# A change to a kernel

A Trainium2 kernel in Tile. Each change is traced through the code before it is run; then its result is given, and at the end why.

## The inputs

The reference program's inputs, by name, type and shape:

~~~text
x: float32 [16, 1024, 64]
adj: int32 [1024, 1024]
L0_gnn_W: float32 [64, 64]
L0_gnn_a: float32 [128, 1]
L1_gnn_w0: float32 [1, 1]
L1_gnn_b0: float32 [1]
L1_gnn_wa: float32 [64]
L1_gnn_ba: float32 [64]
L2_gnn_W: float32 [64, 64]
L2_gnn_a: float32 [128, 1]
L3_gnn_Wh: float32 [4, 64, 64]
L3_gnn_bh: float32 [4, 64]
L3_gnn_Wo: float32 [64, 256]
L3_gnn_bo: float32 [64]
L3_gnn_gamma: float32 [64]
L3_gnn_beta: float32 [64]
~~~

## The kernel

This version passes the check below. Parts that the changes do not touch are left out, as marked.

~~~python
from contextlib import ExitStack
import concourse.bass as bass
import concourse.tile as tile
from concourse import bass_isa, mybir
from concourse.masks import make_identity
from concourse._compat import with_exitstack
F32 = mybir.dt.float32
F32R = mybir.dt.float32r
BF16 = mybir.dt.bfloat16
I32 = mybir.dt.int32
AF = mybir.ActivationFunctionType
ALU = mybir.AluOpType
# ... lines 13 to 43 left out
):
    nc = tc.nc
    B, N, D = x.shape
# ... lines 47 to 49 left out
    NP = HD // P
    GB = 4
    NG = B // GB
    HALF = N // 2
# ... lines 54 to 62 left out
    for g in range(NG):
        t = xpool.tile([P, GB, C, D], F32, tag=f"x{g}", name=f"x{g}")
        xg.append(t)
# ... lines 66 to 81 left out
    def transposed(dst, src, rows, cols):
        pt = ps_t.tile([P, HALF], F32, tag="t", name="wt")
        nc.tensor.transpose(pt[:cols, :rows], src, ident[:rows, :rows])
        nc.vector.tensor_copy(dst, pt[:cols, :rows])
# ... lines 86 to 104 left out
    def normalized(y, dst, n, sq):
# ... lines 106 to 110 left out
        nc.vector.tensor_tensor(sq, y, y, ALU.mult)
        vs = small.tile([P, n], F32, tag="ln_vs", name="ln_vs")
        nc.vector.tensor_reduce(vs, sq, AX.X, ALU.add)
# ... lines 114 to 120 left out
    def features_on_partitions(pool, b):
        pt = ps_s.tile([P, N], F32, tag="s", name=f"pxT_{b}")
# ... lines 123 to 125 left out
        nc.scalar.copy(xT, pt[:D, :])
        return xT
    waiting = []
    def behind(step):
        waiting.append(step)
        while len(waiting) > LAG:
            waiting.pop(0)()
    def drain():
        while waiting:
            waiting.pop(0)()
# ... lines 136 to 142 left out
    def times_values(pool, e, values, dst):
        eT = pool.tile([P, C, P], F32, tag="eT", name="eT")
        for h in range(2):
# ... lines 146 to 149 left out
            if h == 0:
                nc.scalar.copy(eT[:, h * CH : (h + 1) * CH, :], pt)
# ... lines 152 to 155 left out
    def gat_layer(pool, b, w, w2, masks, name):
        xT = features_on_partitions(pool, b)
        pk = ps_s.tile([P, N], F32, tag="s", name=f"pk_{name}_{b}")
        for h in range(2):
            cols = slice(h * HALF, (h + 1) * HALF)
            nc.tensor.matmul(pk[:, cols], w2, xT[:, cols], start=True, stop=True)
# ... lines 162 to 182 left out
        def product(ic, e):
            if ic == 0:
                held["o"] = ps_a.tile([P, C, D], F32, tag="acc", name=f"o_{name}_{b}")
            times_values(pool, e, lambda k: hw[:, k, :D], held["o"][:, ic, :])
            if ic == C - 1:
                finish(held["o"])
# ... lines 189 to 201 left out
        for ic in range(C):
            e = scores(ic)
            behind(lambda ic=ic, e=e: product(ic, e))
# ... lines 205 to 207 left out
    with tc.tile_pool(name="gT", bufs=1) as gtp:
        gT = gtp.tile([P, C, N], F32, tag="gT", name="gT")
        with tc.tile_pool(name="l0m", bufs=1) as l0m, tc.tile_pool(name="stage", bufs=2) as stage, tc.tile_pool(
            name="l0", bufs=2
        ) as l0:
# ... lines 213 to 216 left out
            for c in range(C):
# ... lines 218 to 222 left out
                masks0.append(m0.rearrange("p k q -> p (k q)"))
# ... lines 224 to 234 left out
            for c in range(C):
# ... lines 236 to 238 left out
                for h in range(2):
# ... lines 240 to 243 left out
                    nc.scalar.copy(gT[:, h * CH : (h + 1) * CH, c * P : (c + 1) * P], pt)
            empty = l1c.tile([P, C], F32, tag="empty", name="empty")
            nc.vector.tensor_scalar(empty, deg, 0.0, None, ALU.is_equal)
            drain()
# ... lines 248 to 254 left out
        with tc.tile_pool(name="l1", bufs=1) as l1:
            for g in range(NG):
# ... lines 257 to 320 left out
                sq = l1.tile([P, GB * C, D], F32, tag="z", name=f"sq{g}")
                normalized(
# ... lines 323 to 325 left out
                    sq,
                )
    with tc.tile_pool(name="l2", bufs=2) as l2:
# ... lines 329 to 331 left out
        drain()
# ... lines 333 to 348 left out
    l3 = ctx.enter_context(tc.tile_pool(name="l3", bufs=2))
    zs = {}
    def heads(b):
        xT = features_on_partitions(l3, b)
        hT = l3.tile([P, NP, N], F32, tag="hT", name=f"hT_{b}")
        for n in range(NP):
            ph = ps_s.tile([P, N], F32, tag="s", name=f"phT_{b}_{n}")
            for h in range(2):
                cols = slice(h * HALF, (h + 1) * HALF)
                nc.tensor.matmul(
                    ph[:, cols], whT[:, n * P : (n + 1) * P], xT[:, cols], start=True, stop=True
                )
            nc.scalar.copy(hT[:, n, :], ph)
# ... lines 362 to 373 left out
        def scores(n, ic):
            ss = [ps_s.tile([P, N], F32, tag="s", name="s") for _ in range(2)]
            for h in range(2):
                cols = slice(h * HALF, (h + 1) * HALF)
                for i, s in enumerate(ss):
                    rows = slice(i * D, (i + 1) * D)
                    nc.tensor.matmul(
                        s[:, cols], hT[rows, n, ic * P : (ic + 1) * P], hT[rows, n, cols],
# ... lines 382 to 386 left out
            es = []
            for i, s in enumerate(ss):
                e = l3.tile([P, N], F32, tag="e", name="e", bufs=6)
                row_exp(l3, s, masks[ic], e, total[:, ic % CH, i : i + 1])
                es.append(e)
            return es
        def product(n, ic, es):
            if ic % CH == 0:
                held["o"] = ps_a.tile([P, CH, 2, D], F32, tag="acc", name=f"o_{b}_{n}_{ic}")
            o = held["o"]
            for i, e in enumerate(es):
                at = (2 * n + i) * D
                times_values(l3, e, lambda k: hv[:, k, at : at + D], o[:, ic % CH, i, :])
            if ic % CH == CH - 1:
                finish(n, ic // CH, o, held.pop(("total", n, ic // CH)))
# ... lines 402 to 412 left out
        for n in range(NP):
            for ic in range(C):
                es = scores(n, ic)
                behind(lambda n=n, ic=ic, es=es: product(n, ic, es))
    def head_out(b):
        z = zs.pop(b)
        zT = l3.tile([P, NP, N], F32, tag="zT", name=f"zT_{b}", bufs=1)
        for n in range(NP):
            for q in range(2):
# ... lines 422 to 426 left out
                nc.scalar.copy(
# ... lines 428 to 430 left out
        for h in range(2):
            cols = slice(h * HALF, (h + 1) * HALF)
            for n in range(NP):
                nc.tensor.matmul(
                    ph[:D, cols], woT[:, n, :], zT[:, n, cols], start=(n == 0), stop=(n == NP - 1)
# ... lines 436 to 449 left out
        def scores(ic):
            s = ps_s.tile([P, N], F32, tag="s", name="s")
            for h in range(2):
                cols = slice(h * HALF, (h + 1) * HALF)
                nc.tensor.matmul(
                    s[:, cols], h2T[:, ic * P : (ic + 1) * P], h2T[:, cols], start=True, stop=True
# ... lines 456 to 459 left out
        def product(ic, e):
            if ic == 0:
                held["o"] = ps_a.tile([P, C, D], F32, tag="acc", name=f"o2_{b}")
            times_values(l3, e, lambda k: h2[:, k, :], held["o"][:, ic, :])
            if ic == C - 1:
                finish(held["o"])
# ... lines 466 to 480 left out
        for ic in range(C):
            e = scores(ic)
            behind(lambda ic=ic, e=e: product(ic, e))
# ... lines 484 to 487 left out
    drain()
    head_out(B - 1)
    drain()
# ... lines 491 to 512 left out
):
    nc = tc.nc
    B, N, D = x.shape
# ... lines 516 to 518 left out
    NP = HD // P
    GB = 4
    NG = B // GB
    HALF = N // 2
# ... lines 523 to 531 left out
    for g in range(NG):
        t = xpool.tile([P, C, GB, D], F32, tag=f"x{g}", name=f"x{g}")
        xg.append(t)
# ... lines 535 to 555 left out
    def transposed(dst, src, rows, cols):
        pt = ps_t.tile([P, HALF], F32, tag="t", name="wt")
        nc.tensor.transpose(pt[:cols, :rows], src, ident[:rows, :rows])
        nc.vector.tensor_copy(dst, pt[:cols, :rows])
# ... lines 560 to 563 left out
    def centred(y, n, sq):
# ... lines 565 to 569 left out
        nc.vector.tensor_tensor(sq, y, y, ALU.mult)
        vs = small.tile([P, n], F32, tag="ln_vs", name="ln_vs")
        nc.vector.tensor_reduce(vs, sq, AX.X, ALU.add)
# ... lines 573 to 577 left out
    def normalized(y, dst, n, sq):
        rstd = centred(y, n, sq)
# ... lines 580 to 604 left out
    waiting = []
    def behind(step, lag):
        waiting.append(step)
        while len(waiting) > lag:
            waiting.pop(0)()
    def drain():
        while waiting:
            waiting.pop(0)()
# ... lines 613 to 615 left out
    def load_adj(stage):
        tiles = []
        for c in range(C):
            tiles.append(stage.tile([P, N], I32, tag="adj", name=f"adj{c}", bufs=4))
            nc.sync.dma_start(tiles[c], adj_v[c])
        return tiles
    def adjacency(stage, a_sb, c):
# ... lines 623 to 627 left out
        pt = ps_t.tile([P, C, P], BF16, tag="t", name="paT")
        for k in range(C):
            nc.tensor.transpose(pt[:, k, :], gr_v[:, k, :], ident16)
        (nc.scalar.copy if c % 2 else nc.vector.tensor_copy)(aT[:, :, c * P : (c + 1) * P], pt)
    checks = []
    def gat_weights(W, a, name, zero_mean, queue):
# ... lines 634 to 639 left out
        checks.append((s12, sums))
# ... lines 641 to 645 left out
    def gat_setup(w, name, zero_mean):
# ... lines 647 to 656 left out
        for i in range(2):
            rows = slice(i * D, (i + 1) * D)
            nc.vector.tensor_copy(w4[rows, i : i + 1], wa[rows, 0:1])
            nc.vector.tensor_copy(w4[rows, 2 + i : 3 + i], wa[rows, 1:2])
        if zero_mean:
            less = const.tile([P, P], F32, tag=f"{name}_less", name=f"{name}_less")
            nc.vector.tensor_copy(less, ident)
            for i in range(2):
                rows = slice(i * D, (i + 1) * D)
# ... lines 666 to 674 left out
        else:
            w_out = wd
            for r in range(4):
                rows = slice(r * 32, (r + 1) * 32)
                nc.vector.tensor_copy(ind[rows, r % 2 : r % 2 + 1], ident[rows, r * 32 : r * 32 + 1])
        w["out"] = w_out
    def gat_layer(w, name, zero_mean, extra, first):
# ... lines 682 to 689 left out
        def prep_x(b, h):
# ... lines 691 to 695 left out
            nc.scalar.copy(xT[b][:, h * HALF : (h + 1) * HALF], pt.rearrange("p j q -> p (j q)"))
# ... lines 697 to 724 left out
        def prep_G(b, h):
# ... lines 726 to 728 left out
            cols = slice(h * HALF, (h + 1) * HALF)
            for i in range(2):
                rows = slice(i * D, (i + 1) * D)
                nc.tensor.matmul(pg[:, i, :], w1[rows, :], xT[b][rows, cols], start=True, stop=True)
            nc.scalar.activation(G[b][:, :, cols], pg, AF.Exp, bias=pq[b][2], scale=1.0 - ALPHA)
        def prep_v(b):
# ... lines 735 to 738 left out
            if zero_mean:
                nc.scalar.copy(v[:, :, F], p)
            else:
                only[b] = ring[b % 3]
                nc.scalar.copy(only[b][:, :, 0], p)
            vals[b] = v
        def attention(b):
            held = {}
            def unit(k):
# ... lines 748 to 753 left out
            def product(k, e):
                if k == 0:
                    held["y"] = ps_a.tile([P, HALF], F32, tag="acc", name=f"y_{name}_{b}")
                    if not zero_mean:
                        held["t"] = ps_u.tile([P, HALF], F32, tag="u", name=f"u_{name}_{b}")
                for h in range(2):
                    nc.tensor.matmul(
                        held["y"][h * D : (h + 1) * D, :], vals[b][:, k, :], e[:, h * HALF : (h + 1) * HALF],
                        start=(k == 0), stop=(k == C - 1),
                    )
                if not zero_mean:
                    if k % 2 == 0:
                        held["e"] = e
                    else:
                        for r in range(4):
                            kk, ee = (k - 1, held["e"]) if r < 2 else (k, e)
                            h = r % 2
                            nc.tensor.matmul(
                                held["t"][r * 32 : (r + 1) * 32, :], only[b][:, kk, :],
                                ee[:, h * HALF : (h + 1) * HALF], start=(kk < 2), stop=(kk >= C - 2),
                            )
            def evict():
                y = ep.tile([P, HALF], F32, tag="y", name=f"yT_{name}_{b}")
                nc.scalar.copy(y, held["y"])
                t = y
                if not zero_mean:
                    t = pool.tile([P, HALF], F32, tag="ysum", name=f"ysum_{name}_{b}")
                    nc.scalar.copy(t, held["t"])
                held["s"] = (y, t)
            def project():
# ... lines 784 to 788 left out
                for j in range(CH):
                    for h, po in enumerate(pos):
                        rows = slice(h * D, (h + 1) * D)
# ... lines 792 to 827 left out
            def store():
                rows = slice(b % 2 * C, (b % 2 + 1) * C)
                scaled(xb(b), held["m"], [t[:, rows] for t in stats[b // 2]["n"]], range(C))
            return unit, product, [evict, project, divide, residual, norm, shift, store]
        slots = {}
        def at(t, k, task):
            slots.setdefault((t, k), []).append(task)
# ... lines 835 to 840 left out
        for b in range(0, B, 2):
            chain = [(lambda b=b, h=h: prep_x(b, h), -2, h) for h in range(2)]
            chain += [(lambda b=b: prep_s(b), -2, 2), (lambda b=b: prep_top(b), -2, 3)]
            chain += [(lambda b=b: prep_p(b), -1, 1)]
            chain += [(lambda b=b, h=h: prep_G(b, h), -1, 2 + h) for h in range(2)]
            chain += [(lambda b=b: prep_v(b), -1, 4), (lambda b=b: prep_v(b + 1), 0, 4)]
            for task, t, k in chain:
                if b + t < 0:
                    ahead.append(task)
# ... lines 850 to 855 left out
        for t in range(B + 1):
            for k in range(C):
                if t < B:
                    unit, product, _ = work[t]
                    e = unit(k)
                    behind(lambda product=product, k=k, e=e: product(k, e), LAG)
                elif t == B and k == 0:
                    drain()
                if t < B or (t == B and k < 3):
                    for task in slots.get((t, k), []):
                        task()
        return [task for t in range(B, B + 3) for k in range(C) for task in slots.get((t, k), []) if (t, k) >= (B, 3)]
# ... lines 868 to 873 left out
    def layer3_weights(pool):
# ... lines 875 to 880 left out
            )
        wo = pool.tile([D, HD], F32, tag="wo", name="wo", bufs=1)
        nc.sync.dma_start(wo, L3_Wo)
        bhr = pool.tile([1, HD], F32, tag="bhr", name="bhr", bufs=1)
        nc.sync.dma_start(bhr, L3_bh.rearrange("h d -> (h d)").unsqueeze(0))
        less = pool.tile([D, 2, D], F32, tag="less", name="less", bufs=1)
        last = pool.tile([1, 2, D], F32, tag="last", name="last", bufs=1)
        def setup():
            for n in range(NP):
                transposed(whT[:, n * P : (n + 1) * P], wl[:, n].rearrange("p i c -> p (i c)"), P, P)
            for n in range(NP):
                transposed(woT[:, n, :], wo[:, n * P : (n + 1) * P], D, P)
            nc.vector.memset(last, 0.0)
            for i in range(2):
                nc.vector.tensor_scalar(less[:, i, :], ident[:D, :D], ident[:D, D - 1 : D], None, ALU.subtract)
                nc.vector.memset(last[:, i, D - 1 : D], 1.0)
            pw = ps_t.tile([P, HALF], F32, tag="t", name="pw")
            nc.tensor.matmul(pw[:, :HD], less.rearrange("c i d -> c (i d)"), whT[:D, :], start=True, stop=False)
            nc.tensor.matmul(pw[:, :HD], last.rearrange("c i d -> c (i d)"), bhr, start=False, stop=True)
            nc.vector.memset(wb, 0.0)
            for n in range(NP):
                for i in range(2):
                    rows = slice(i * D, (i + 1) * D)
                    at = (2 * n + i) * D
                    nc.vector.tensor_copy(wb[rows, n, i * D : (i + 1) * D], pw[rows, at : at + D])
                    nc.vector.tensor_copy(wb[rows, n, P + i : P + i + 1], ident[rows, (i + 1) * D - 1 : (i + 1) * D])
            nc.vector.memset(pair_ones, 0.0)
            for i in range(2):
                nc.vector.memset(pair_ones[i * D : (i + 1) * D, i : i + 1], 1.0)
        return setup
    def nodes_adj(c):
        a_sb = l3.tile([P, N], I32, tag="e", name=f"adj3_{c}", bufs=8)
        nc.sync.dma_start(a_sb, adj_v[c])
        def convert():
            nc.vector.tensor_scalar(
                aN[:, c, :].rearrange("p (k q) -> p k q", q=P), a_sb.rearrange("p (q k) -> p k q", k=C),
                0.0, None, ALU.is_gt,
            )
            own = aN[:, c, c * P : (c + 1) * P]
            nc.vector.tensor_tensor(own, own, ident16, ALU.max)
        return convert
    xT2, hTs, shifts, vals, zs = {}, {}, {}, {}, {}
    def shift_of(key, sq):
        pn = ps_t.tile([P, HALF], F32, tag="t", name="pn")
        n = sq.shape[1] // P
        for c in range(n):
            nc.tensor.matmul(
                pn[:, 2 * c : 2 * c + 2], sq[:, c * P : (c + 1) * P], pair_ones, start=True, stop=True
            )
        top = small.tile([P, 1], F32, tag="top", name="top")
        nc.vector.tensor_reduce(top, pn[:, : 2 * n], AX.X, ALU.max)
        gtop = small.tile([P, 1], F32, tag="gtop", name="gtop")
        nc.gpsimd.partition_all_reduce(gtop, top, P, bass_isa.ReduceOp.max)
        sh = small.tile([P, 1], F32, tag="shift", name="shift", bufs=6)
        nc.vector.tensor_scalar(sh, gtop, -1.0, HEADROOM, ALU.mult, ALU.add)
        shifts[key] = sh
    def prep_x(b, h):
        pt = ps_t.tile([P, CH, P], F32, tag="t", name="pxT")
        for j in range(CH):
            c = h * CH + j
            nc.tensor.transpose(pt[:, j, :], x_pair(b, c), ident)
        if h == 0:
            xT2[b] = l3a.tile([P, N], F32, tag="xT", name=f"xT_{b}", bufs=1)
        nc.scalar.copy(xT2[b][:, h * HALF : (h + 1) * HALF], pt.rearrange("p j q -> p (j q)"))
    def prep_v(b):
        v = l3a.tile([P, C, D], F32, tag="vals", name=f"vals_{b}")
        nc.gpsimd.tensor_copy(v[:, :, : D - 1], xb(b)[:, :, : D - 1])
        nc.gpsimd.memset(v[:, :, D - 1 : D], 1.0)
        vals[b] = v
    def prep_h(b, n, h):
        pts = [ps_t.tile([P, HALF], F32, tag="t", name="phT") for _ in range(2)]
        cols = slice(h * HALF, (h + 1) * HALF)
        for i, pt in enumerate(pts):
            rows = slice(i * D, (i + 1) * D)
            nc.tensor.matmul(
                pt, whT[rows, n * P : (n + 1) * P], xT2[b][rows, cols], start=True, stop=True
            )
        for i, pt in enumerate(pts):
            if h == 0:
                hTs[b + i, n] = (
# ... lines 961 to 969 stand in the diff
            s = ps_s.tile([P, 2, HALF], F32, tag="s", name="s")
            hT = hTs[b, n][0]
            cols = slice(h * HALF, (h + 1) * HALF)
            for i in range(2):
                rows = slice(i * D, (i + 1) * D)
                nc.tensor.matmul(
                    s[:, i, :], hT[rows, k * P : (k + 1) * P], hT[rows, cols], start=True, stop=True
                )
            e = l3.tile([P, 2, HALF], F32, tag="e", name="e", bufs=8)
            nc.scalar.activation(e, s, AF.Exp, bias=shifts[b, n])
            nc.vector.tensor_tensor(e, e, bc_mid(aT[:, k, cols], 2), ALU.mult)
            return e
        def product(k, h, e):
            if k == 0:
                held[h] = ps_h.tile([P, HALF], F32, tag="acc", name=f"y_{b}_{n}_{h}")
            for i in range(2):
                nc.tensor.matmul(
                    held[h][i * D : (i + 1) * D, :], vals[b][:, k, :], e[:, i, :],
                    start=(k == 0), stop=(k == C - 1),
                )
            if k == C - 1:
                if h == 0:
                    held["y"] = l3.tile([P, N], F32, tag="y", name=f"yT_{b}_{n}")
                nc.scalar.copy(held["y"][:, h * HALF : (h + 1) * HALF], held[h])
        def project(c0, c1):
            if n == 0 and c0 == 0:
                zs[b] = l3.tile([P, C, HD], F32, tag="z", name=f"z_{b}", bufs=1)
            m = c1 - c0
            pt = ps_t.tile([P, HALF], F32, tag="t", name="po")
            o = pt[:, : m * (P + 2)].rearrange("p (c f) -> p c f", c=m)
            for c in range(c0, c1):
                nc.tensor.matmul(
                    o[:, c - c0, :], held["y"][:, c * P : (c + 1) * P], wb[:, n, :],
                    start=True, stop=True,
                )
            total = sums[:, b, 2 * n : 2 * n + 2, c0:c1].rearrange("p i c -> p c i")
            nc.vector.tensor_copy(total, o[:, :, P : P + 2])
            rt = small.tile([P, 3, 2], F32, tag="rt3", name="rt3")
            nc.vector.reciprocal(rt[:, :m, :], o[:, :, P : P + 2])
            v = l3.tile([P, 3, P], F32, tag="v3", name="v3")
            for i in range(2):
                nc.vector.tensor_tensor(
                    v[:, :m, i * D : (i + 1) * D], o[:, :, i * D : (i + 1) * D],
                    bc_last(rt[:, :m, i], D), ALU.mult,
                )
            leaky(zs[b][:, c0:c1, n * P : (n + 1) * P], v[:, :m, :])
        def unit(k, h):
            return [scores(k + j, h) for j in range(2)]
        def products(k, h, es):
            for j, e in enumerate(es):
                product(k + j, h, e)
        units = [(lambda k=k, h=h: unit(k, h), lambda es, k=k, h=h: products(k, h, es))
                 for h in range(2) for k in range(0, C, 2)]
        return units, project
    def prep_out(b):
        st = {}
        def z_T(n, q):
            if n == 0 and q == 0:
                st["zT"] = l3.tile([P, NP, N], F32, tag="zT", name=f"zT_{b}", bufs=1)
            pt = ps_t.tile([P, CH, P], F32, tag="t", name="pzT")
            for j in range(CH):
                nc.tensor.transpose(pt[:, j, :], zs[b][:, q * CH + j, n * P : (n + 1) * P], ident)
            nc.scalar.copy(
                st["zT"][:, n, q * HALF : (q + 1) * HALF], pt.rearrange("p c q -> p (c q)")
            )
        def h_2T():
            hT = l3.tile([P, 2, HALF], F32, tag="h2T", name=f"h2T_{b}", bufs=1)
            sq = l3.tile([P, HALF], BF16, tag="h2sq", name=f"h2sq_{b}", bufs=1)
            hTs[b] = hT, sq
            pt = ps_t.tile([P, HALF], F32, tag="t", name="ph2T")
            for n in range(NP):
                for h in range(2):
                    nc.tensor.matmul(
                        pt[h * D : (h + 1) * D, :], woT[:, n], st["zT"][:, n, h * HALF : (h + 1) * HALF],
                        start=(n == 0), stop=(n == NP - 1),
                    )
            nc.vector.tensor_copy(hT[:, 0, :], pt)
            nc.scalar.activation(sq, pt, AF.Square)
            nc.scalar.copy(hT[:D, 1, :], pt[D:, :])
            nc.vector.tensor_copy(hT[D:, 1, :], pt[:D, :])
        def h_2v():
            v = l3.tile([P, C, D], F32, tag="h2v", name=f"h2v_{b}", bufs=1)
            pt = ps_t.tile([P, C, D], F32, tag="t", name="ph2v")
            for c in range(C):
                nc.tensor.transpose(pt[:, c, :], hTs[b][0][:D, c // CH, c % CH * P : (c % CH + 1) * P], ident[:D, :D])
# ... lines 1055 to 1057 left out
    def head_out(b):
        held = {}
        def scores(k):
            s = ps_s.tile([P, 2, HALF], F32, tag="s", name="s")
            hT = hTs[b][0]
            for i in range(2):
                rows = slice(i * D, (i + 1) * D)
                nc.tensor.matmul(
                    s[:, i, :], hT[rows, (i + k // CH) % 2, k % CH * P : (k % CH + 1) * P], hT[rows, 0, :],
# ... lines 1067 to 1075 left out
        def unit(k):
# ... lines 1077 to 1079 left out
        def add_up(k):
            for j, e in enumerate(held.pop(k)):
# ... lines 1082 to 1086 left out
        def products(k, es):
            if k == 0:
                held["o"] = ps_h.tile([P, HALF], F32, tag="acc2", name=f"y2_{b}")
            for j, e in enumerate(es):
# ... lines 1091 to 1095 left out
            if k == C - 2:
                y = ep.tile([P, HALF], F32, tag="y", name=f"y2T_{b}")
                nc.scalar.copy(y, held["o"])
# ... lines 1099 to 1130 left out
        units = [
            (lambda k=k: unit(k), lambda es, k=k: products(k, es), lambda k=k: add_up(k))
            for k in range(0, C, 2)
        ]
        return units, [gather, layer, residual, finish]
# ... lines 1136 to 1141 left out
    ) as ps_u, tc.tile_pool(name="gat0", bufs=2, reuse_waits="tile") as gp:
        later = {}
        def first(ahead):
            with tc.tile_pool(name="stage", bufs=2, reuse_waits="tile") as stage:
# ... lines 1146 to 1167 left out
    with tc.tile_pool(name="l1", bufs=2, reuse_waits="tile") as l1, tc.tile_pool(
        name="ps_l", bufs=2, space=bass.MemoryType.PSUM, reuse_waits="tile"
    ) as ps_l:
# ... lines 1171 to 1174 left out
        def prep_l1(g):
# ... lines 1176 to 1187 left out
                ts[q], rs[q] = t, r
            def exponents(q):
                t, r = ts[q], rs[q]
                top = small.tile([P, 1], F32, tag="top1", name="top1")
                nc.vector.tensor_scalar(t, r, wa, None, ALU.mult, ALU.max, accum_out=top)
                nc.vector.tensor_tensor(top, top, ba, ALU.add)
                down = small.tile([P, 1], F32, tag="down1", name="down1")
                nc.vector.scalar_tensor_tensor(down, ba, HEADROOM, top, ALU.add, ALU.subtract)
                nc.scalar.activation(t, r, AF.Exp, bias=down, scale=wa)
                nc.vector.tensor_tensor(r, r, t, ALU.mult)
            def halves(q, k):
                if q == 0 and k == 0:
                    his[g] = l1.tile([P, C, 2, 2, P], F32R, tag="hi", name=f"hi{g}")
                    los[g] = l1.tile([P, C, 2, 2, P], F32R, tag="lo", name=f"lo{g}")
                src = (rs, ts)[k][q]
                pe = ps_l.tile([P, C, P], F32, tag="l", name="pe")
                for c in range(C):
                    nc.tensor.transpose(pe[:, c, :], src[:, c * P : (c + 1) * P], ident)
                hi, lo = his[g][:, :, q, k, :], los[g][:, :, q, k, :]
                nc.scalar.copy(hi, pe)
                nc.vector.tensor_tensor(lo, pe, hi.bitcast(F32), ALU.subtract)
            exps = [lambda q=q: exponents(q) for q in range(2)]
            ends = [lambda q=q, k=k: halves(q, k) for q in range(2) for k in range(2)]
            return [
                [lambda: softplus(0)], [lambda: softplus(1)], [exps[0]], [exps[1], ends[0]],
                [ends[1]], [ends[2]], [ends[3]], [],
            ]
        def product_l1(g, ic):
            po = ps_a.tile([P, 2, 2, P], F32, tag="acc", name=f"po{g}_{ic}")
            for k in range(C):
                for e in (his[g], los[g]):
                    nc.tensor.matmul(
                        po.rearrange("p q k f -> p (q k f)"), aR[:, k, ic * P : (ic + 1) * P],
                        e[:, k].rearrange("p q k f -> p (q k f)"),
                        start=(k == 0 and e is his[g]), stop=(k == C - 1 and e is los[g]),
                    )
            return po
        def average(g, ic, po, st):
            r = l1.tile([P, 2, P], F32, tag="r1", name="r1")
            nc.vector.reciprocal(r, po[:, :, 1, :])
            nc.vector.tensor_tensor(r, po[:, :, 0, :], r, ALU.mult)
            y = xg[g][:, ic]
            yf = y.rearrange("p b d -> p (b d)")
            nc.vector.tensor_tensor(yf, r.rearrange("p q f -> p (q f)"), yf, ALU.add)
            for b in range(GB):
                nc.vector.bn_stats(st[:, ic * GB + b, :], y[:, b, :])
        for i, todo in enumerate(prep_l1(0)):
            for task in todo + ending[i : i + 1] * (i < 3):
                task()
        last = ending[3:]
        for g in range(NG):
            ahead = prep_l1(g + 1) if g + 1 < NG else [[] for _ in range(C)]
            st = l1.tile([P, C * GB, 6], F32, tag="st1", name=f"st{g}")
            for ic in range(C):
                po = product_l1(g, ic)
                average(g, ic, po, st)
                for task in ahead[ic] + last[ic : ic + 1]:
                    task()
            y = xg[g].rearrange("p c b d -> p (c b) d")
            mo = {}
            def shift(mo=mo, end=moments(st)):
                mo["n"] = end()
            def rows(c, y=y, mo=mo):
                scaled(y, y, mo["n"], range(c * 8, c * 8 + 8))
            last = [shift] + [lambda c=c, rows=rows: rows(c) for c in range(C * GB // 8)]
    l3a = ctx.enter_context(tc.tile_pool(name="l3a", bufs=2, side="right", reuse_waits="tile"))
    slots, mids = {}, {}
    work = [[heads(b, n) for n in range(NP)] for b in range(B)]
    outs = [(prep_out(b), head_out(b)) for b in range(B)]
    LAST = 20
    E = B - 1
    def at(b, j, task, where=slots):
        where.setdefault((b, j), []).append(task)
    for c in range(C):
        convert = {}
        at(0, c, lambda c=c, convert=convert: convert.update(go=nodes_adj(c)))
        at(0, c + 2, lambda convert=convert: convert["go"]())
    for b in range(B):
        z_T, h_2T, h_2v = outs[b][0]
        gather, layer, residual, finish = outs[b][1][1]
# ... lines 1268 to 1288 stand in the diff
    ahead = []
# ... lines 1290 to 1301 stand in the diff
            if b + t < 0:
                ahead.append(task)
            else:
                at(b + t, j, task, where)
# ... lines 1306 to 1312 stand in the diff
        def first(ahead):
            for task in ahead:
                task()
        ending = gat_layer(later["w2"], "l2", True, extra, first)
    for j, task in zip((0, 1, 2, 4, 5, 6), ending):
        at(0, j, task)
    for c in range(C):
        own = aT[:, c, c * P : (c + 1) * P]
        nc.vector.tensor_tensor(own, own, ident16, ALU.max)
    early.close()
    l3 = ctx.enter_context(tc.tile_pool(name="l3", bufs=2, reuse_waits="tile"))
    ps_h = ctx.enter_context(tc.tile_pool(name="ps_h", bufs=1, space=bass.MemoryType.PSUM, reuse_waits="tile"))
    ps_s = ctx.enter_context(tc.tile_pool(name="ps_s", bufs=2, space=bass.MemoryType.PSUM, reuse_waits="tile"))
    aN = l3.tile([P, C, N], BF16, tag="aN", name="aN", bufs=1)
    def tasks(where, b, j):
        for task in where.get((b, j), []):
            task()
    for b in range(B):
# ... lines 1331 to 1337 stand in the diff
            if unit:
# ... lines 1339 to 1346 stand in the diff
    drain()
    for j in range(LAST + 4, LAST + 8):
        tasks(slots, E, j)
    ok = []
    def check(ap, op, bound):
        t = small.tile([P, ap.shape[1]], F32, tag=f"ok{len(ok)}", name="ok", bufs=1)
        nc.vector.tensor_scalar(t, ap, bound, None, op)
        r = flags[:, len(ok) : len(ok) + 1]
        nc.vector.tensor_reduce(r, t, AX.X, ALU.min)
        ok.append(r)
    flags = small.tile([P, 8], F32, tag="flags", name="flags", bufs=1)
    nc.vector.memset(flags, 1.0)
    check(adj_low, ALU.is_le, 0.0)
    for s12, s in checks:
        check(s12.rearrange("p b c f -> p (b c f)"), ALU.is_ge, -MOST_SCORE)
        check(s12.rearrange("p b c f -> p (b c f)"), ALU.is_le, MOST_SCORE)
        check(s.rearrange("p b c -> p (b c)"), ALU.is_ge, LEAST_SUM)
    check(sums.rearrange("p b h c -> p (b h c)"), ALU.is_ge, LEAST_SUM)
    least = small.tile([P, 1], F32, tag="least", name="least")
    nc.vector.tensor_reduce(least, flags, AX.X, ALU.min)
    pl = ps_t.tile([P, HALF], F32, tag="t", name="pl")
    nc.tensor.transpose(pl[:1, :P], least, ident)
    least1 = small.tile([1, 1], F32, tag="least1", name="least1")
    nc.vector.tensor_reduce(least1, pl[:1, :P], AX.X, ALU.min)
    nc.vector.tensor_scalar(redo, least1, -1.0, 1.0, ALU.mult, ALU.add)
def kernel_body(tc, *args):
    nc = tc.nc
    with tc.tile_pool(name="flag", bufs=1) as fp:
        redo = fp.tile([1, 1], I32, tag="redo", name="redo")
        fast_path(tc, redo, *args)
        again = nc.values_load(redo[0:1, 0:1], min_val=0, max_val=1)
        with tc.If(again == 1):
            general_path(tc, *args)
_INS = [
    "x", "adj", "L0_gnn_W", "L0_gnn_a", "L1_gnn_w0", "L1_gnn_b0", "L1_gnn_wa", "L1_gnn_ba",
    "L2_gnn_W", "L2_gnn_a", "L3_gnn_Wh", "L3_gnn_bh", "L3_gnn_Wo", "L3_gnn_bo",
    "L3_gnn_gamma", "L3_gnn_beta",
]
_OUTS = [((16, 1024, 64), "float32")]
def kernel(**inputs):
    import numpy as _np
    import concourse.bacc as _bacc
    import concourse.tile as _tile
    from concourse import mybir as _mybir
    from concourse.bass_utils import run_bass_kernel_spmd as _run
    nc = _bacc.Bacc("TRN2", target_bir_lowering=False, num_devices=1)
    arrays, args = {}, []
    for name in _INS:
        a = _np.ascontiguousarray(inputs[name])
        arrays[f"in_{name}_dram"] = a
        args.append(nc.dram_tensor(f"in_{name}_dram", a.shape, _mybir.dt.from_np(a.dtype), kind="ExternalInput").ap())
    for i, (shape, dtype) in enumerate(_OUTS):
        dt = _mybir.dt.from_np(_np.dtype(dtype))
        args.append(nc.dram_tensor(f"out_{i}_dram", shape, dt, kind="ExternalOutput").ap())
    with _tile.TileContext(nc) as tc:
        kernel_body(tc, *args)
    r = _run(nc, [arrays], core_ids=[0])
    got = tuple(r.results[0][f"out_{i}_dram"] for i in range(len(_OUTS)))
    return got[0]
~~~

## The check

Each version is built for the chip and then run in the instruction-level simulator with its race detector on. The run must end, and the outputs must be finite and agree with the reference within bounds. A version can fail by a data race, a semaphore race, a deadlock, NaN or inf, wrong values, a read of memory that it has not written, or a refusal by the build. The simulator fills memory that was never written with NaN and refuses most reads of bytes that still belong to an earlier tile. Tile gives a tile its slot at its first write; tiles of one tag take their slots in the order in which the code first writes them, while other ready work may be reordered; a deadlock over slots is found when the kernel is built.

## Change 1, to the kernel above

~~~diff
--- before.py
+++ after.py
@@ -961,9 +961,12 @@
                     l3a.tile([P, N], F32, tag="hT", name=f"hT_{b + i}_{n}", bufs=4),
                     l3a.tile([P, N], BF16, tag="hsq", name=f"hsq_{b + i}_{n}", bufs=2),
                 )
+            nc.scalar.copy(hTs[b + i, n][0][:, cols], pt)
+    def prep_sq(b, n, h):
+        cols = slice(h * HALF, (h + 1) * HALF)
+        for i in range(2):
             hT, sq = hTs[b + i, n]
-            nc.scalar.copy(hT[:, cols], pt)
-            nc.scalar.activation(sq[:, cols], pt, AF.Square)
+            nc.scalar.activation(sq[:, cols], hT[:, cols], AF.Square)
     def heads(b, n):
         held = {}
         def scores(k, h):
@@ -1268,21 +1271,21 @@
         parts = [
             lambda p=work[b][n][1], c=c: p(c, min(c + 3, C)) for n in range(NP) for c in range(0, C, 3)
         ]
-        chain = [(parts[0], 0, 6), (parts[1], 0, 9), (parts[2], 0, 10)]
+        chain = [(parts[0], 0, 6), (parts[1], 0, 10), (parts[2], 0, 11)]
         chain += [(lambda q=q, z_T=z_T: z_T(0, q), 0, 12 + q) for q in range(2)]
         rest = parts[3:] + [lambda q=q, z_T=z_T: z_T(1, q) for q in range(2)]
         rest.append(h_2T)
         rest += [lambda b=b: shift_of(b, hTs[b][1]), h_2v]
         if b < E:
-            places = ((0, 16), (1, 1), (1, 2), (1, 2), (1, 3), (1, 4), (1, 5), (1, 6))
+            places = ((0, 16), (1, 2), (1, 3), (1, 3), (1, 4), (1, 5), (1, 6), (1, 7))
         else:
             places = ((0, 14), (0, 17), (0, 17), (0, 18), (0, 18), (0, 19), (0, 19), (0, 19))
         order = (0, 1, 3, 2, 4, 5, 6, 7) if b < E else range(8)
         chain += [(rest[i], *places[i]) for i in order]
         if b < E - 1:
-            places = ((1, 19), (2, 0), (2, 7), (2, 12))
+            places = ((2, 1), (2, 2), (2, 8), (2, 13))
         else:
-            places = [(E - b, LAST + 4 * (b + 1 - E) + i) for i in range(4)]
+            places = [(E - b, LAST + 2 + 2 * (b + 1 - E) + i) for i in range(4)]
         chain += [(task, *p) for task, p in zip((gather, layer, residual, finish), places)]
         for task, t, j in chain:
             at(b + t, j, task)
@@ -1290,12 +1293,14 @@
     for b in range(0, B, 2):
         for t, j, task, where in (
             (-1, 5, lambda b=b: prep_x(b, 0), slots), (-1, 7, lambda b=b: prep_x(b, 1), slots),
-            (-1, 11, lambda b=b: prep_h(b, 0, 0), mids), (-1, 14, lambda b=b: prep_h(b, 0, 1), mids),
+            (-1, 11, lambda b=b: prep_h(b, 0, 0), mids), (-1, 12, lambda b=b: prep_sq(b, 0, 0), slots),
+            (-1, 14, lambda b=b: prep_h(b, 0, 1), mids), (-1, 15, lambda b=b: prep_sq(b, 0, 1), slots),
             (-1, 13, lambda b=b: prep_v(b), slots),
             (-1, 17, lambda b=b: shift_of((b, 0), hTs[b, 0][1]), slots),
             (-1, 18, lambda b=b: shift_of((b + 1, 0), hTs[b + 1, 0][1]), slots),
-            (0, 3, lambda b=b: prep_h(b, 1, 0), mids), (0, 5, lambda b=b: prep_h(b, 1, 1), mids),
-            (0, 7, lambda b=b: shift_of((b, 1), hTs[b, 1][1]), slots),
+            (0, 0, lambda b=b: prep_h(b, 1, 0), mids), (0, 1, lambda b=b: prep_sq(b, 1, 0), slots),
+            (0, 4, lambda b=b: prep_h(b, 1, 1), mids), (0, 5, lambda b=b: prep_sq(b, 1, 1), slots),
+            (0, 6, lambda b=b: shift_of((b, 1), hTs[b, 1][1]), slots),
             (0, 11, lambda b=b: shift_of((b + 1, 1), hTs[b + 1, 1][1]), slots),
             (0, 10, lambda b=b: prep_v(b + 1), slots),
         ):
@@ -1306,7 +1311,7 @@
     with tc.tile_pool(name="ps_g", bufs=1, space=bass.MemoryType.PSUM, reuse_waits="tile") as ps_g, tc.tile_pool(
         name="gat2", bufs=2, reuse_waits="tile"
     ) as gp:
-        places = ((15, 0), (15, 1), (15, 3), (15, 4), (15, 5), (15, 6), (15, 7))
+        places = [(15, j) for j in (0, 1, 2, 3, 3, 4, 5, 6, 7)]
         extra = {p: [task] for p, task in zip(places, ahead)}
         for p, task in zip(((0, 1), (0, 3), (0, 7), (1, 3), (1, 7)), last):
             extra.setdefault(p, []).append(task)
@@ -1331,7 +1336,7 @@
         units = [(*u, None) for u in work[b][0][0] + work[b][1][0]]
         outer = outs[b - 1][1][0] if b else [None] * 4
         for i, unit in enumerate(outer):
-            units.insert(8 + 3 * i if b < E else 16 + i, unit)
+            units.insert(9 + 3 * i if b < E else 16 + i, unit)
         if b == E:
             units += outs[b][1][0]
         for j, unit in enumerate(units):
@@ -1339,8 +1344,9 @@
                 es = unit[0]()
             tasks(mids, b, j)
             if unit:
-                drain()
-                behind(lambda product=unit[1], es=es: product(es), 1)
+                while len(waiting) > 1:
+                    waiting.pop(0)()
+                waiting.append(lambda product=unit[1], es=es: product(es))
                 if unit[2]:
                     unit[2]()
             tasks(slots, b, j)
~~~

### Trace

1. The diff, hunk by hunk.
 - Hunk 1: `prep_h` keeps only the ScalarE copy into `hT`. New `prep_sq` squares `hT[:, cols]` into `sq[:, cols]` (tags `hT` bufs 4, `hsq` bufs 2).
 - Hunk 2: `project`, `z_T`, `h_2T`, `shift_of`, `h_2v` and the end tasks move to later or other slots (tags `y`, `z`, `zT`, `h2T`, `h2v`).
 - Hunk 3: two `prep_sq` tasks are added for each of t = -1 and t = 0, and `prep_h` and `shift_of` for n = 1 move.
 - Hunk 4: `places` for the layer-2 phase grows from 7 entries to 9.
 - Hunk 5: outer units are inserted at 9 + 3i instead of 8 + 3i.
 - Hunk 6: products lag two units instead of one (tag `e` bufs 8).

2. Hunk 1, operands. `nc.scalar.activation(sq[:, cols], hT[:, cols], AF.Square)` reads SBUF F32 and writes SBUF BF16. ScalarE can read and write SBUF, and the partition range is all 128. `hT[:, cols]` is written by `nc.scalar.copy(hTs[b + i, n][0][:, cols], pt)` in `prep_h` of the same b, n, h. Both names come from `hTs[b + i, n]`, set when h == 0. The operand is legal; what remains is whether each `prep_sq` is called after its `prep_h`, and called at all.

3. Hunk 6, the lag. At a real unit, entries are popped until one remains and the new one is appended. Unit 0 leaves [0], unit 1 leaves [0, 1], unit 2 pops 0 and leaves [1, 2]. So real unit m runs product m-2. Does tag `e` overrun? At b = 0, j < 8, each step writes two e tiles and one `adj3` tile: indices 3j, 3j+1, 3j+2.
 - Index 3j reuses 3j-8, the second e of unit j-3, read by the product run at j-1.
 - Index 3j+1 reuses `adj3` of j-3, converted at slot j-1.
 - Index 3j+2 reuses the first e of j-2, whose product runs at j before `tasks(slots, b, j)`.
 Without adj tiles, the six live e tiles of three head units fit eight slots. No blocked slot here.

4. Hunks 2 and 5, `project`. n = 0, h = 0 ends with unit 3, whose product runs at j = 5; parts[0] is at 6. h = 1 ends with unit 7: its product runs at j = 9 when that unit is real, and at j = 10 for b = 0 where j = 9 is `None`. parts[1] moved to 10, after the product in that step.
 For n = 1 and b < E, head units 8 to 15 sit at j = 8, 10, 11, 13, 14, 16, 17, 19. Unit 11 at j = 13 has its product at 15, or at 16 for b = 0; parts[3] is at 16. Unit 15 at j = 19 has its product at (b+1, 1); parts[4] is at (1, 2). For b = E, unit 11's product is at 13 and parts[3] at 14; unit 15's is at 17 and parts[4] at 17. All reads of `held["y"]` follow its copies.

5. Hunk 2, the output chain. For b < E-1 the last outer unit is at j = 18 of b+1, its product at (b+2, 0), and `gather` is at (2, 1). For b = E-1 the outer units are at 16 to 19 of E, the last product is at 21, and `gather` at 22. For b = E `drain()` precedes 24, where its `gather` runs. `finish` lands at 25 and 27, inside `range(LAST + 4, LAST + 8)`, so none is dropped.
 `h2v` at (E, 19) reuses the single slot still read by products 18 and 19. Those products read e tiles and the old `h2v`, not the new one, so no cycle shows. The bodies of `layer` and `residual` are left out.

6. Hunk 3, slots in the steady state. n = 1: `prep_h` at mids 0 and 4, `prep_sq` at slots 1 and 5, `shift_of` at 6 and 11, scores from j = 8. `hT` for n = 1 of pair b+2 is written at (b+2, 0), after its slot's last scores at (b+1, 19). `hsq` for n = 1 is first written at (b, 1), after `shift_of` at (b-1, 18). For n = 0 at b ≥ 2, `prep_h` runs at 11 and 14, `prep_sq` at 12 and 15, `shift_of` at 17 and 18. These orders hold.

7. Hunk 4 with b = 0. The entries with t = -1 give b + t = -1 < 0, so they go to `ahead` in the tuple's order:
 - 0: prep_x(0, 0)
 - 1: prep_x(0, 1)
 - 2: prep_h(0, 0, 0)
 - 3: prep_sq(0, 0, 0)
 - 4: prep_h(0, 0, 1)
 - 5: prep_sq(0, 0, 1)
 - 6: prep_v(0)
 - 7, 8: shift_of for (0, 0) and (1, 0)
 Nine tasks meet nine places, `(0, 1, 2, 3, 3, 4, 5, 6, 7)`. Does the repeated 3 put two tasks at one place? The next line is `extra = {p: [task] for p, task in zip(places, ahead)}`. A dict comprehension assigns one value per key. Key (15, 3) first receives [task 3] and is then replaced by [task 4]. The `setdefault(p, []).append` form is used only afterwards, for `last`. So `prep_sq(0, 0, 0)` is dropped and never called. The old list had seven distinct places for seven tasks.

8. Consequence. `prep_sq(0, 0, 0)` was the only writer of `sq[:, 0:HALF]` for `hsq_0_0` and `hsq_1_0`, since `prep_h` no longer squares. `prep_sq(0, 0, 1)` at (15, 4) is the first write of each tile and gives it its slot, but covers only columns HALF to N. At (15, 6) `shift_of((0, 0), hTs[0, 0][1])` loops over `n = sq.shape[1] // P` chunks, all N columns, and `nc.tensor.matmul(pn[:, 2 * c : 2 * c + 2], sq[:, c * P : (c + 1) * P], pair_ones, ...)` starts with c = 0. That reads columns 0 to 127, which no instruction has written under this tile. At (15, 7) the second tile is read the same way. How `gat_layer` consumes `extra` is left out, but the key is overwritten before it is passed.

9. Weighing. The dropped task is certain on every schedule, because it is lost in Python while the kernel is written. Step 5's interleaving at the end stays only possible and unproved. The first fault forecast is the `shift_of` matmul reading the never-written half of `hsq_0_0`, bytes either untouched or left by an earlier pool's tile. The read itself is met first, before `top` and `shift`.

Verdict before the run: it reads memory that it has not written, or goes out of bounds (chance of passing: 3 in 100).

### Result

The version read memory that it had not written, or went out of bounds.

~~~text
RuntimeError: Attempt to read data for sbuf tensor hsq_0_0_5617 (id: 820) accessed memory that's potentially conflicting with
  - lo3_3434 (line 1204, id: 492)
~~~

## Trying a fix

Steps 7 and 8 found it. The tensor read is `hsq_0_0_5617` (id 820); `lo3_3434` (line 1204, id 492) is the `l1` tile whose bytes still lie under its unwritten half. The repair must keep both tasks at (15, 3), in order.

~~~diff
--- before.py
+++ after.py
@@ -1313,5 +1313,7 @@
     ) as gp:
         places = [(15, j) for j in (0, 1, 2, 3, 3, 4, 5, 6, 7)]
-        extra = {p: [task] for p, task in zip(places, ahead)}
+        extra = {}
+        for p, task in zip(places, ahead):
+            extra.setdefault(p, []).append(task)
         for p, task in zip(((0, 1), (0, 3), (0, 7), (1, 3), (1, 7)), last):
             extra.setdefault(p, []).append(task)
~~~

All nine tasks now reach `gat_layer`, and `prep_sq(0, 0, 0)` writes the first half of both `hsq` tiles before `shift_of` reads them. The left-out consumer of `extra` likely walks each list, since the entries are lists. The remaining risk is the interleaved end of the last two heads; its printed slot orders leave no visible cycle, so passing is likely. Chance of passing: 88 in 100.

The patched version passed the check.

The run confirms that the lost task was the fault; how `gat_layer` reads the lists, which the forecast marked as likely, is left out. The patch cures it and gives up nothing of the change. "must keep both tasks at (15, 3)" is too narrow: distinct keys in `places` would also keep every task. The end interleaving passed only together with the rest, and the patched version was not run on a chip.

## Why change 1 failed

The rule, from Python, is that a dict built by comprehension keeps one value per key. Before the change the Square stood beside the copy in `prep_h`, so no square could be lost without the copy.

The code settles that the squares would be missing on a chip too: no instruction there computes them, so the maximum behind the shift would be taken partly over leftover bytes. Whether the output would then be wrong is not run.

The trace in hindsight. The forecast was right. Step 7 decided it by finding the repeated key, and step 8 followed the loss to the first unwritten chunk. Step 9 left open whether the bytes were "untouched or left by an earlier pool's tile"; the message settles the latter for `hsq_0_0`. A clash for `hsq_1_0` was never reached. Step 5 rested on the left-out bodies of `layer` and `residual`, and the order in which step 8 runs the places on the left-out consumer of `extra`; the loss of the task rested on neither. Step 5's end interleaving, kept as a possibility, stands unchanged in the patched version, which settles it for the simulator only.

To carry over. When a change adds tasks to a schedule that is turned into a dict, check that the keys are distinct as well as equal in count to the tasks, or that tasks with one key are collected in a list. When a write is split out of one function into its own task, check that each such task reaches the schedule before its reader.
